# A change to a kernel

A Trainium2 kernel in raw Bass. Each change is traced through the code before it is run; then its result is given, and at the end why.

## The inputs

From the reference program:

~~~python
kernel_name = 'mk_adaln_d1_jaxref_r4_f95c16'
~~~

The reference program's inputs, by name, type and shape:

~~~text
L0_attn_u: float32 [1, 2048, 512]
L0_attn_in_proj_w: float32 [2320, 512]
L0_attn_conv_w: float32 [1280, 4]
L0_attn_conv_b: float32 [1280]
L0_attn_dt_bias: float32 [16]
L0_attn_A_log: float32 [16]
L0_attn_D_skip: float32 [16]
L0_attn_norm_w: float32 [1024]
L0_attn_out_proj_w: float32 [512, 1024]
L0_ffn_w_gate: float32 [512, 2048]
L0_ffn_w_up: float32 [512, 2048]
L0_ffn_w_down: float32 [2048, 512]
L0_c: float32 [1, 512]
L0_wmod: float32 [512, 3072]
~~~

## The kernel

This version passes the check below. Parts that the changes do not touch are left out, as marked.

~~~python
from contextlib import ExitStack
import concourse.bass as bass
from concourse import mybir
F32 = mybir.dt.float32
F32R = mybir.dt.float32r
BF16 = mybir.dt.bfloat16
ALU = mybir.AluOpType
ACT = mybir.ActivationFunctionType
AX = mybir.AxisListType
P = 128
L = 2048
D = 512
DI = 1024
NS = 128
NH = 16
HD = DI // NH
KT = D // P
CT = DI // P
NXBC = CT + 2
DIN = 2 * DI + 2 * NS + NH
TB = 512
NB = L // TB
TT = TB // P
NCH = L // P
EPS = 1e-5
FI = 2048
NIC = FI // 512
TAPS = 4
WP = DIN // 8
NWP = DIN // WP
WORDER = tuple(range(NWP - 1, NWP)) + tuple(range(DI // WP, NWP - 1)) + tuple(range(DI // WP))
NJ = 1 + NXBC + CT
NST = NXBC + CT
# ... lines 34 to 41 left out
def broadcast(ap, shape):
    return ap.broadcast_to(shape)
def three_pass(pe, out, pairs):
    n = len(pairs)
    for i, (lh, ll, rh, rl) in enumerate(pairs):
        pe.matmul(out, lh, rh, start=(i == 0), stop=False)
# ... lines 48 to 53 stand in the diff
        def sem(name):
            if name not in sems:
                sems[name] = ctx.enter_context(nc.semaphore(name))
            return sems[name]
        def sb(name, shape, dt=F32, stack=ctx):
            return stack.enter_context(nc.sbuf_tensor(name, shape, dt))
        xz_dram = nc.dram_tensor("xz_scratch", [NCH, P, NST, P], F32).ap()
        x1_dram = nc.dram_tensor("x1_scratch", [NCH, P, D], F32).ap()
        gT_dram = nc.dram_tensor("gT_scratch", [2, NCH, P, D], F32).ap()
        ident = sb("ident", [P, P])
        upto = sb("upto", [P, P])
        after = sb("after", [P, P])
        after_r = sb("after_r", [P, P], F32R)
        ones = sb("ones", [P, P])
        eps = sb("eps", [P, TT])
# ... lines 69 to 80 stand in the diff
    for i in range(TT):
        ins = dve.bn_stats(stats[:, i, :], x_tiles[:, i, :])
    ins.then_inc(step, 1)
# ... lines 84 to 86 left out
    for i in range(TT):
        ins = dve.bn_aggr(mv[:, i, :], stats[:, i, :])
    ins.then_inc(step, 1)
def inverse_deviation(pool, sem, tag, blk, mv, rstd, neghalf, eps):
    pool.wait_ge(sem(f"{tag}_ln_step"), blk * 2 + 2)
    pool.wait_ge(sem(f"{tag}_xn_ready"), blk * TT + 1)
    pool.tensor_tensor(rstd[:, :], mv[:, :, 1], eps[:, :], ALU.add).then_inc(sem(f"{tag}_rstd"), 1)
    pool.wait_ge(sem(f"{tag}_rstd"), blk * 2 + 1)
    pool.tensor_tensor(rstd[:, :], rstd[:, :], neghalf[:, :], ALU.pow).then_inc(sem(f"{tag}_rstd"), 1)
# ... lines 96 to 113 left out
def split_tile(dve, sem, tag, n, full, high, low):
    view = full.rearrange("p (k t) -> p k t", k=KT)
    dve.wait_ge(sem(f"{tag}_modulated"), n + 3)
# ... lines 117 to 124 stand in the diff
        win_h = sb("win_h", [P, KT, DIN], F32R)
# ... lines 126 to 146 stand in the diff
        rstd = sb("rstd", [P, TT])
        turn_bank = [ps[:, 0, :], ps[:, 1, :]]
        acc_bank = [ps[:, 2 + q, :] for q in range(4)]
        dt_bank = ps[:, 6, :]
        mod_bank = ps[:, 7, :]
# ... lines 152 to 162 left out
        with nc.Block() as block:
            @block.sync
            def _(sp):
                for t in stored:
                    sp.sem_inc(t, 16)
# ... lines 168 to 184 stand in the diff
                        k = slot_of(item)
# ... lines 186 to 189 left out
                        tile_at = NXBC + t if is_z else t
# ... lines 191 to 200 stand in the diff
            def _(pool):
                pool.memset(ones[:, :], 1.0).then_inc(sem("const_made"), 1)
                pool.memset(neghalf[:, :], -0.5)
                pool.memset(eps[:, :], EPS)
                pool.memset(ident[:, :], 0.0).then_inc(sem("const_made"), 1)
                pool.wait_ge(sem("const_made"), 2)
                pool.affine_select(out=ident[:, :], in_=ident[:, :], compare_op=ALU.not_equal, fill=1.0, base=0,
                                   pattern=[[-1, P]], channel_multiplier=1).then_inc(sem("const_made"), 1)
                pool.affine_select(out=upto[:, :], in_=ones[:, :], compare_op=ALU.is_ge, fill=0.0, base=0,
# ... lines 210 to 221 stand in the diff
                dve.sem_inc(sem("p_xn_ready"), 1)
                dve.memset(xraw[:, :, 0:TAPS - 1], 0.0).then_inc(sem("tail_kept"), 1)
                dve.wait_ge(sem("c_silu"), 1)
                dve.tensor_copy(cwide[:, :, :], csilu[:, :].unsqueeze(2).broadcast_to([P, KT, P]))\
                   .then_inc(sem("c_wide"), 1)
                dve.wait_ge(sem("const_made"), 5)
                dve.tensor_copy(after_r[:, :], after[:, :]).then_inc(sem("after_rounded"), 1)
                def keep_columns(n, row):
                    dve.wait_ge(sem("mod_turned"), n + 1)
                    src = dt_bank.rearrange("p (k t) -> p k t", k=KT)[:, :, 0]
                    dve.tensor_scalar(modcol[:, n, :], src, 1.0 if row in (1, 4) else 0.0, None, ALU.add)\
                       .then_inc(sem("mod_column"), 1)
# ... lines 234 to 245 left out
                def convolve(b, t):
# ... lines 247 to 251 left out
                    dve.tensor_scalar(u, xraw[:, t, TAPS - 1:TAPS - 1 + TB], cw[:, t, TAPS - 1:TAPS], cb[:, t:t + 1],
                                      ALU.mult, ALU.add).then_inc(sem("conv_step"), 1)
                    for k in range(TAPS - 1):
                        dve.wait_ge(sem("conv_step"), m * TAPS + k + 1)
                        dve.scalar_tensor_tensor(out=u, in0=xraw[:, t, k:k + TB], scalar=cw[:, t, k:k + 1], in1=u,
                                                 op0=ALU.mult, op1=ALU.add).then_inc(sem("conv_step"), 1)
                def keep_tail(b):
                    dve.wait_ge(sem("conv_step"), (b * NXBC + NXBC) * TAPS)
                    dve.tensor_copy(xraw[:, :, 0:TAPS - 1], xraw[:, :, TB:TB + TAPS - 1])\
# ... lines 261 to 268 stand in the diff
                def split_weights(i):
                    dve.wait_ge(sem("win_high"), i + 1)
# ... lines 271 to 287 stand in the diff
                statistics(0)
                normalise(0, 0)
                normalise(0, 1)
                keep_columns(0, 0)
                keep_columns(1, 1)
                for i in range(TT):
                    split(0, i, 0)
# ... lines 295 to 308 stand in the diff
                act.sem_inc(sem("evacuated"), 3)
# ... lines 310 to 312 left out
                def keep_row(r):
                    act.wait_ge(sem("mod_product"), r + 1)
                    act.activation(modrow[:, r, :], mod_bank, ACT.Copy).then_inc(sem("mod_row"), 1)
                def round_weights(i):
                    act.wait_ge(sem(f"win_loaded{i % 2}"), 16 * (i // 2) + 16)
                    act.activation(win_h[:, :, piece(i)], raw[:, i % 2, :, :], ACT.Copy)\
                       .then_inc(sem("win_high"), 1)
                def modulate(b, i):
                    modulate_tile(act, sem, "p", b * TT + i, turn_bank[i % 2], hT[:, i % 2, :],
# ... lines 322 to 342 left out
                def block_body(b, has_next):
                    for j in range(NJ):
                        evacuate(b, j)
                        if 3 <= j < 3 + NXBC:
# ... lines 347 to 365 stand in the diff
                pe.sem_inc(sem("dt_turned"), 1)
                def mod_row(r):
                    if r >= 1:
                        pe.wait_ge(sem("mod_row"), r)
                    pe.wait_ge(sem(f"wm_loaded{r % 2}"), 16 * (r // 2) + 16)
                    for kt in range(KT):
                        last = pe.matmul(mod_bank, cwide[:, kt, :], wm[:, r % 2, kt, :], start=(kt == 0),
                                         stop=(kt == KT - 1))
                    last.then_inc(sem("mod_product"), 1)
                def turn_row(n, row):
                    pe.wait_ge(sem("mod_row"), row + 1)
                    if n >= 1:
                        pe.wait_ge(sem("mod_column"), n)
                    for kt in range(KT):
                        last = pe.transpose(dt_bank[:, kt * P:(kt + 1) * P], modrow[:, row, kt * P:(kt + 1) * P],
                                            ident[:, :])
                    last.then_inc(sem("mod_turned"), 1)
                def turn(b, i):
                    turn_tile(pe, sem, "p", b * TT + i, xn[:, i % 2, :], turn_bank[i % 2], ident)
                def project(b, j, slot, first):
# ... lines 386 to 389 left out
                        pe.wait_ge(sem("win_low"), pieces_until(c0))
                    if j == 0:
                        pe.wait_ge(sem("p_h_split"), b * TT + TT + 2)
# ... lines 393 to 399 left out
                    three_pass(pe, acc_bank[j % 4],
                               [(win_h[:, kt, c0:c0 + P], win_l[:, kt, c0:c0 + P], *rhs[kt]) for kt in range(KT)])\
                        .then_inc(sem("product_ready"), 1)
                def turn_dt(b):
                    pe.wait_ge(sem("evacuated"), b * NJ + 1 + 3)
                    if isinstance(b, int) and b == 0:
# ... lines 406 to 411 stand in the diff
                def block_body(b, has_next, slot, first=False):
                    for j in range(NJ):
                        project(b, j, slot, first)
                        if j == 2:
# ... lines 416 to 421 stand in the diff
                turn_row(0, 0)
                mod_row(1)
                turn_row(1, 1)
                for i in range(TT):
                    turn(0, i)
                block_body(0, True, 0, first=True)
# ... lines 428 to 464 stand in the diff
        step_l = sb("step_l", [P, NH, P], F32R)
        M = sb("M", [P, 2, NH, P])
# ... lines 467 to 473 left out
        dx = sb("dx", [P, CT, P])
        y1 = sb("y1", [P, CT, P])
        y = sb("y", [P, CT, P])
        y_h = sb("y_h", [P, CT, P], F32R)
        y_l = sb("y_l", [P, CT, P], F32R)
# ... lines 479 to 484 left out
        mv = sb("mv_s", [P, 2, 2])
        rstd = sb("rstd_s", [P, 2])
        xn = sb("xn_s", [P, 2, D])
# ... lines 488 to 490 left out
        seg_bank = [ps[:, 0, :], ps[:, 1, :]]
# ... lines 492 to 495 left out
        out_bank = ps[:, 6, :]
# ... lines 497 to 500 left out
        with nc.Block() as block:
# ... lines 502 to 505 left out
            def load_x(eng, c, r):
                eng.dma_start(xres[:, r, :], one(x_view, c)).then_inc(sem(f"xres_loaded{r}"), 16)
# ... lines 508 to 515 left out
            def chunk_cols(ap, c):
                if isinstance(c, int):
                    return ap[:, c, :]
                return ap[:, bass.ds(c, 1), :].rearrange("p o h -> p (o h)")
            def by_head(ap, width):
                return ap.unsqueeze(2).broadcast_to([P, NH, width])
# ... lines 522 to 530 left out
            def _(sp):
                sp.sem_inc(sem("x1_stored0"), 16)
# ... lines 533 to 550 stand in the diff
                    sp.dma_start(one(gT_dram[1], c), g_l[:, r, :].bitcast(F32)).then_inc(sem(f"g_stored{r}"), 16)
                def store_x1(c, r):
                    sp.wait_ge(sem("x1_made"), c + 1)
                    sp.dma_start(one(x1_dram, c), x1[:, r, :]).then_inc(sem(f"x1_stored{r}"), 16)
# ... lines 555 to 582 left out
            def _(pool):
# ... lines 584 to 597 stand in the diff
                        .then_inc(sem("x1_rstd"), 1)
                    pool.wait_ge(sem("x1_rstd"), c * 2 + 1)
                    pool.tensor_tensor(rstd[:, r:r + 1], rstd[:, r:r + 1], neghalf[:, 0:1], ALU.pow)\
                        .then_inc(sem("x1_rstd"), 1)
                def invert_rms(c):
                    pool.wait_ge(sem("rms_step"), c + 1)
                    pool.tensor_tensor(rms[:, :], rms[:, :], neghalf[:, 0:1], ALU.pow)\
                        .then_inc(sem("rms_inverted"), 1)
                def fade(c):
# ... lines 607 to 613 stand in the diff
                        pool.wait_ge(sem("seg_read"), (c + 2) * 4)
# ... lines 615 to 622 left out
                        invert(c - 1, 1 - r)
# ... lines 624 to 634 stand in the diff
                low_steps(1)
                over_chunks(pool, body)
                invert_rms(NCH - 1)
# ... lines 638 to 696 stand in the diff
                        dve.wait_ge(sem("M_ready"), c * 4)
                    dve.tensor_tensor(cbm[:, :], cb_ps, upto[:, :], ALU.mult).then_inc(sem("cb_masked"), 1)
                def mask_decay(c, r):
                    dve.wait_ge(sem("cb_masked"), c + 1)
                    for g in range(4):
                        dve.wait_ge(sem("seg_exp"), c * 4 + g + 1)
                        m = M[:, r, 4 * g:4 * g + 4, :]
                        dve.tensor_tensor(m, m, cbm[:, :].unsqueeze(1).broadcast_to([P, 4, P]), ALU.mult)\
                           .then_inc(sem("M_ready"), 1)
                def weigh_x(c, r):
                    dve.wait_ge(sem("x_turned"), c + 1)
                    src = pair_flat.rearrange("p (h d) -> p h d", h=NH)
# ... lines 709 to 720 stand in the diff
                        mask_cb(c + 1)
# ... lines 722 to 728 left out
                    dve.wait_ge(sem("state_faded"), c + 1)
                    dve.tensor_tensor(state[:, :], faded[:, :], pair_flat, ALU.add).then_inc(sem("state_made"), 1)
# ... lines 731 to 770 left out
                def centre(c, r):
                    dve.wait_ge(sem("x1_rstd"), c * 2 + 2)
                    dve.tensor_scalar(xn[:, r, :], x1[:, r, :], mv[:, r, 0:1], rstd[:, r:r + 1],
                                      ALU.subtract, ALU.mult).then_inc(sem("x1_centred"), 1)
                def split_g(c, r):
# ... lines 776 to 779 left out
                    dve.tensor_tensor(g_l[:, r, :], g[:, r, :], g_h[:, r, :], ALU.subtract).then_inc(sem("g_low"), 1)
                def finish(c, r):
# ... lines 782 to 785 left out
                    dve.wait_ge(sem(f"x1_stored{r}"), k * 16 + 16)
# ... lines 787 to 798 stand in the diff
                mean_square(NCH - 1)
# ... lines 800 to 802 left out
                centre(NCH - 1, 1)
# ... lines 804 to 821 stand in the diff
                        act.activation(M[:, r, 4 * g:4 * g + 4, :].rearrange("p h l -> p (h l)"), seg_bank[g % 2],
                                       ACT.Exp).then_inc(sem("seg_exp"), 1)
# ... lines 824 to 858 left out
                modulate_g(NCH - 2, 0)
# ... lines 860 to 871 stand in the diff
                      .then_inc(sem("cb_ready"), 1)
                def segments(c, groups, first=False):
                    pe.wait_ge(sem("step_high"), c + 1)
# ... lines 875 to 881 stand in the diff
                            pe.wait_ge(sem("seg_exp"), c * 4 + g - 1)
                        pe.matmul(seg_bank[g % 2], after_r[:, :],
                                  step_h[:, 4 * g:4 * g + 4, :].rearrange("p h l -> p (h l)"), start=True, stop=False)
                        pe.matmul(seg_bank[g % 2], after_r[:, :],
                                  step_l[:, 4 * g:4 * g + 4, :].rearrange("p h l -> p (h l)"), start=False, stop=True)\
                          .then_inc(sem("seg_read"), 1)
                def turn_x(c, r, first=False):
# ... lines 889 to 894 left out
                    if not (isinstance(c, int) and c <= 1):
                        pe.wait_ge(sem("rms_step"), c - 1)
# ... lines 897 to 903 stand in the diff
                    for kt in range(KT):
                        last = pe.transpose(out_bank[:, kt * P:(kt + 1) * P], xn[:, r, kt * P:(kt + 1) * P], ident[:, :])
                    last.then_inc(sem("x1_turned"), 1)
                def square_sum(c):
                    pe.wait_ge(sem("squares_summed"), c + 1)
                    pe.matmul(ss_ps, ysum[:, :], ones[:, 0:1], start=True, stop=True).then_inc(sem("rms_ready"), 1)
                def body(c, r, prev, prev2, nxt):
                    pe.wait_ge(sem("x_weighed"), c + 1)
# ... lines 912 to 923 left out
                    pe.wait_ge(sem("off_scaled"), c + 1)
# ... lines 925 to 960 left out
def ffn_stage(nc, sem, sb0, ps, w_gu, w_down, x1_dram, gT_dram, out, modrow):
    with ExitStack() as st:
        def sb(name, shape, dt=F32):
            return sb0(name, shape, dt, st)
# ... lines 965 to 967 left out
        RING = 3
# ... lines 969 to 972 left out
        raw = sb("ffn_raw", [P, RING, 1024])
# ... lines 974 to 982 left out
        first = sb("first", [P, 2, TB], BF16)
# ... lines 984 to 992 left out
        with nc.Block() as block:
            @block.sync
            def _(sp):
                with sp.Fori(0, NN) as N:
                    for p in range(6):
                        sp.wait_ge(sem("piece_split"), N * 6 + p + 1)
                        if p < 4:
                            src = w_gu[bass.ds(N % NIC, 1), p, :, :].rearrange("o p n -> p (o n)")
                        else:
                            src = w_down[bass.ds(N % NIC, 1), p - 4, :, :].rearrange("o p n -> p (o n)")
# ... lines 1003 to 1038 left out
            def flat(ap):
                return ap.rearrange("p a k q -> p (a k q)")
# ... lines 1041 to 1075 left out
            def _(dve):
# ... lines 1077 to 1080 left out
                def split_down(N):
                    for p in (4, 5):
# ... lines 1083 to 1085 left out
                        dst = slice((p - 4) * 2, (p - 4) * 2 + 2)
# ... lines 1087 to 1233 left out
~~~

## The check

Each version is built for the chip and then run in the instruction-level simulator with its race detector on. The run must end, and the outputs must be finite and agree with the reference within bounds. A version can fail by a data race, a semaphore race, a deadlock, NaN or inf, wrong values, a read of memory that it has not written, or a refusal by the build. The simulator fills memory that was never written with NaN and refuses most reads of bytes that still belong to an earlier tile.

## Change 1, to the kernel above

~~~diff
--- before.py
+++ after.py
@@ -48,6 +48,20 @@
         pe.matmul(out, lh, rl, start=False, stop=False)
         last = pe.matmul(out, ll, rh, start=False, stop=(i == n - 1))
     return last
+class Mixer:
+    def __init__(self, nc, sb):
+        self.wo_h = sb("wo_h", [P, CT, D], F32R)
+        self.wo_h_at = nc.sbuf_top
+        self.wo_l = sb("wo_l", [P, CT, D], F32R)
+        self.wo_l_at = nc.sbuf_top
+        self.dA_h = sb("dA_h", [P, NCH, NH], F32R)
+        self.dA_l = sb("dA_l", [P, NCH, NH], F32R)
+        decays = sb("decays", [P, 2, NCH, NH])
+        self.decays_at = nc.sbuf_top
+        self.grown = decays[:, 0, :, :]
+        self.whole = decays[:, 1, :, :]
+        self.dt_left = sb("dt_left", [P, NCH, NH])
+        self.dskip = sb("dskip", [P, CT])
 def build(nc, x, w_in, w_out, conv_w, conv_b, dt_bias, a_log, d_skip, norm_w, w_gu, w_down, c, w_mod, out):
     with ExitStack() as ctx:
         sems = {}
@@ -69,12 +83,18 @@
         neghalf = sb("neghalf", [P, TT])
         modrow = sb("modrow", [P, 6, D])
         modcol = sb("modcol", [P, 4, KT])
-        dt_raw = sb("dt_raw", [P, NCH, NH])
+        dt = sb("dt", [P, NCH, NH])
         ps = ctx.enter_context(nc.psum_tensor("ps", [P, 8, 512], F32))
-        project_stage(nc, sem, sb, ps, x, w_in, conv_w, conv_b, dt_bias, c, w_mod, xz_dram,
-                      ident, upto, after, after_r, ones, neghalf, eps, modrow, modcol, dt_raw)
-        scan_stage(nc, sem, sb, ps, x, w_out, a_log, d_skip, norm_w, xz_dram, x1_dram, gT_dram,
-                   ident, upto, after, after_r, ones, neghalf, eps, modrow, modcol, dt_raw)
+        def over(name, shape, place, dt=F32):
+            return nc.alloc_sbuf_tensor_at(name, shape, dt, offset=place)
+        with ExitStack() as mixer:
+            mx = Mixer(nc, lambda name, shape, dt=F32: mixer.enter_context(nc.sbuf_tensor(name, shape, dt,
+                                                                                          side="right")))
+            project_stage(nc, sem, sb, ps, x, w_in, w_out, conv_w, conv_b, dt_bias, a_log, d_skip, norm_w, c, w_mod,
+                          xz_dram, ident, upto, after, after_r, ones, neghalf, eps, modrow, modcol, dt, mx,
+                          over)
+            scan_stage(nc, sem, sb, ps, x, xz_dram, x1_dram, gT_dram, ident, upto, after_r, ones, neghalf, eps,
+                       modcol, dt, mx)
         ffn_stage(nc, sem, sb, ps, w_gu, w_down, x1_dram, gT_dram, out, modrow)
 def tile_statistics(dve, sem, tag, blk, x_tiles, stats, mv, idle):
     step = sem(f"{tag}_ln_step")
@@ -117,8 +137,8 @@
     dve.tensor_copy(high, view).then_inc(sem(f"{tag}_h_high"), 1)
     dve.wait_ge(sem(f"{tag}_h_high"), n + 1)
     dve.tensor_tensor(low, view, high, ALU.subtract).then_inc(sem(f"{tag}_h_split"), 1)
-def project_stage(nc, sem, sb0, ps, x, w_in, conv_w, conv_b, dt_bias, c, w_mod, xz_dram,
-                  ident, upto, after, after_r, ones, neghalf, eps, modrow, modcol, dt_raw):
+def project_stage(nc, sem, sb0, ps, x, w_in, w_out, conv_w, conv_b, dt_bias, a_log, d_skip, norm_w, c, w_mod,
+                  xz_dram, ident, upto, after, after_r, ones, neghalf, eps, modrow, modcol, dt, mx, over):
     with ExitStack() as st:
         def sb(name, shape, dt=F32):
             return sb0(name, shape, dt, st)
@@ -126,21 +146,34 @@
         win_l = sb("win_l", [P, KT, DIN], F32R)
         raw = sb("win_raw", [P, 2, KT, WP])
         hT_h = sb("hT_h", [P, 2, KT, TB], F32R)
+        steps_at = nc.sbuf_base - 2 * KT * TB * 4
         hT_l = sb("hT_l", [P, 2, KT, TB], F32R)
-        xblk = sb("xblk", [P, TT, D])
-        xn = sb("xn", [P, 2, D])
-        hT = sb("hT", [P, 2, D])
+        wm = over("wm", [P, 2, KT, D], mx.wo_h_at)
+        xblk = over("xblk", [P, TT, D], mx.wo_l_at)
+        xn = over("xn", [P, 2, D], mx.wo_l_at + TT * D * 4)
+        hT = over("hT", [P, 2, D], mx.wo_l_at + (TT + 2) * D * 4)
         xraw = sb("xraw", [P, NXBC, TAPS - 1 + TB])
         conv = sb("conv", [P, 2, TB])
         stage = sb("stage", [P, 6, TB])
-        wm = sb("wm", [P, 2, KT, D])
         dtT = sb("dtT", [P, TB])
         cw = sb("cw", [P, NXBC, TAPS])
         cb = sb("cb", [P, NXBC])
         dtb = sb("dtb", [P, NH])
         ccol = sb("ccol", [P, KT])
         csilu = sb("csilu", [P, KT])
-        cwide = sb("cwide", [P, KT, P])
+        cwide = over("cwide", [P, KT, P], mx.decays_at)
+        nw = sb("nw", [P, CT])
+        alog = sb("alog", [P, NH])
+        arow = sb("arow", [P, NH])
+        NC = NCH * NH
+        steps = over("steps", [P, 8, NC], steps_at)
+        neg, na, e, t1, d, z, q, ln = (steps[:, k, :] for k in range(8))
+        more = over("more", [P, 2, NC], steps_at + 2 * KT * TB * 4)
+        dA = more[:, 0, :]
+        left = more[:, 1, :]
+        raw_flat = raw[:, :, :, :].rearrange("p s k w -> p s (k w)")
+        wo_raw = raw_flat[:, :, 0:D]
+        wo_s = raw_flat[:, :, D:2 * D]
         idle = sb("idle", [P, 1])
         stats = sb("stats", [P, TT, 6])
         mv = sb("mv", [P, TT, 2])
@@ -168,17 +201,14 @@
                 sp.dma_start(ccol[:, :], c).then_inc(sem("c_loaded"), 16)
                 for r in range(2):
                     sp.dma_start(wm[:, r, :, :], w_mod[:, :, r * D:(r + 1) * D]).then_inc(sem(f"wm_loaded{r}"), 16)
-                for dst, src in ((cw[:, :, :], conv_w), (cb[:, :], conv_b), (dtb[:, :], dt_bias)):
+                for dst, src in ((cw[:, :, :], conv_w), (cb[:, :], conv_b), (dtb[:, :], dt_bias), (alog[:, :], a_log),
+                                 (nw[:, :], norm_w), (mx.dskip[0:HD, :], d_skip[0]), (mx.dskip[HD:P, :], d_skip[1])):
                     sp.dma_start(dst, src).then_inc(sem("params_loaded"), 16)
                 for i in range(NWP):
                     if i >= 2:
                         sp.wait_ge(sem("win_low"), i - 1)
                     sp.dma_start(raw[:, i % 2, :, :], w_in[:, :, piece(i)])\
                       .then_inc(sem(f"win_loaded{i % 2}"), 16)
-                for r in range(2, 4):
-                    sp.wait_ge(sem("mod_product"), r - 1)
-                    sp.dma_start(wm[:, r % 2, :, :], w_mod[:, :, r * D:(r + 1) * D])\
-                      .then_inc(sem(f"wm_loaded{r % 2}"), 16)
                 with sp.Fori(0, NB) as b:
                     for item in made:
                         is_z, t = item
@@ -191,10 +221,6 @@
                         sp.dma_start(
                             xz_dram[bass.ds(b * TT, TT), :, tile_at, :].rearrange("c p t -> p c t"),
                             stage[:, k, :].rearrange("p (c t) -> p c t", c=TT)).then_inc(stored[k], 16)
-                for r in range(4, 6):
-                    sp.wait_ge(sem("mod_product"), r - 1)
-                    sp.dma_start(wm[:, r % 2, :, :], w_mod[:, :, r * D:(r + 1) * D])\
-                      .then_inc(sem(f"wm_loaded{r % 2}"), 16)
                 for t in stored:
                     sp.wait_ge(t, 16 + 16 * (NST // 6) * NB)
             @block.gpsimd
@@ -210,12 +236,32 @@
                                    pattern=[[1, P]], channel_multiplier=-1).then_inc(sem("const_made"), 1)
                 pool.affine_select(out=after[:, :], in_=ones[:, :], compare_op=ALU.is_gt, fill=0.0, base=0,
                                    pattern=[[-1, P]], channel_multiplier=1).then_inc(sem("const_made"), 1)
-                with pool.Fori(0, NB) as b:
+                def load_x(b):
                     pool.wait_ge(sem("p_xn_ready"), b * TT + 1)
-                    pool.dma_start(xblk[:, :, :],
-                                   x[bass.ds(b * TT, TT), :, :].rearrange("t p d -> p t d"))\
+                    pool.dma_start(xblk[:, :, :], x[bass.ds(b * TT, TT), :, :].rearrange("t p d -> p t d"))\
                         .then_inc(sem("x_loaded"), 16)
+                def load_wm(r):
+                    pool.wait_ge(sem("mod_product"), r - 1)
+                    pool.dma_start(wm[:, r % 2, :, :], w_mod[:, :, r * D:(r + 1) * D])\
+                        .then_inc(sem(f"wm_loaded{r % 2}"), 16)
+                load_x(0)
+                inverse_deviation(pool, sem, "p", 0, mv, rstd, neghalf, eps)
+                load_x(1)
+                pool.wait_ge(sem("win_low"), NWP - 2)
+                load_wm(2)
+                load_wm(3)
+                inverse_deviation(pool, sem, "p", 1, mv, rstd, neghalf, eps)
+                load_wm(4)
+                load_wm(5)
+                with pool.Fori(2, NB) as b:
+                    load_x(b)
                     inverse_deviation(pool, sem, "p", b, mv, rstd, neghalf, eps)
+                for t in range(CT):
+                    if t >= 2:
+                        pool.wait_ge(sem("wo_split"), t - 1)
+                    else:
+                        pool.wait_ge(sem("win_low"), NWP)
+                    pool.dma_start(wo_raw[:, t % 2, :], w_out[t]).then_inc(sem(f"wo_loaded{t % 2}"), 16)
             @block.vector
             def _(dve):
                 dve.sem_inc(sem("p_h_split"), 2)
@@ -261,8 +307,8 @@
                        .then_inc(sem("tail_kept"), 1)
                 def add_dt_bias(b):
                     dve.wait_ge(sem("dt_turned"), b + 2)
-                    dve.tensor_tensor(dt_raw[:, bass.ds(b * TT, TT), :] if not isinstance(b, int) else
-                                      dt_raw[:, b * TT:(b + 1) * TT, :],
+                    dve.tensor_tensor(dt[:, bass.ds(b * TT, TT), :] if not isinstance(b, int) else
+                                      dt[:, b * TT:(b + 1) * TT, :],
                                       dt_bank.rearrange("p (t c) -> p t c", t=TT)[:, :, P - NH:P],
                                       dtb[:, :].unsqueeze(1).broadcast_to([P, TT, NH]), ALU.add)\
                        .then_inc(sem("dt_kept"), 1)
@@ -271,17 +317,73 @@
                     cols = piece(i)
                     dve.tensor_tensor(win_l[:, :, cols], raw[:, i % 2, :, :], win_h[:, :, cols], ALU.subtract)\
                        .then_inc(sem("win_low"), 1)
+                link = [0]
+                def linked(ins):
+                    link[0] += 1
+                    ins.then_inc(sem("dve_link"), 1)
+                    dve.wait_ge(sem("dve_link"), link[0])
+                def set_gate(row):
+                    size, sign = modrow[:, 0, :], modrow[:, 3, :]
+                    linked(dve.scalar_tensor_tensor(out=size, in0=row, scalar=-1.0, in1=row, op0=ALU.mult, op1=ALU.max))
+                    linked(dve.tensor_scalar(sign, row, 0.0, 2.0, ALU.is_ge, ALU.mult))
+                    linked(dve.tensor_scalar(sign, sign, -1.0, None, ALU.add))
+                    linked(dve.scalar_tensor_tensor(out=row, in0=size, scalar=0.25, in1=sign, op0=ALU.max,
+                                                    op1=ALU.mult))
+                flat_dt = dt[:, :, :].rearrange("p c h -> p (c h)")
+                def softplus_exponent():
+                    dve.wait_ge(sem("dt_kept"), NB)
+                    linked(dve.tensor_scalar(neg, flat_dt, -1.0, None, ALU.mult))
+                    dve.tensor_tensor(na, flat_dt, neg, ALU.min).then_inc(sem("dt_neg"), 1)
+                def softplus_ratio():
+                    dve.wait_ge(sem("dt_exp"), 1)
+                    dve.tensor_scalar(t1, e, 1.0, None, ALU.add).then_inc(sem("dt_one"), 1)
+                    dve.wait_ge(sem("dt_one"), 1)
+                    linked(dve.tensor_scalar(d, t1, 1.0, None, ALU.subtract))
+                    linked(dve.tensor_scalar(z, d, 0.0, None, ALU.is_equal))
+                    linked(dve.tensor_tensor(d, d, z, ALU.add))
+                    linked(dve.reciprocal(q, d))
+                    linked(dve.tensor_tensor(q, q, e, ALU.mult))
+                def softplus_end():
+                    dve.wait_ge(sem("dt_ln"), 1)
+                    linked(dve.tensor_tensor(q, q, ln, ALU.mult))
+                    linked(dve.tensor_tensor(z, z, e, ALU.mult))
+                    linked(dve.tensor_tensor(q, q, z, ALU.add))
+                    linked(dve.scalar_tensor_tensor(out=flat_dt, in0=flat_dt, scalar=0.0, in1=q, op0=ALU.max,
+                                                    op1=ALU.add))
+                    by_chunk = dA.rearrange("p (c h) -> p c h", h=NH)
+                    dve.scalar_tensor_tensor(out=by_chunk, in0=dt[:, :, :], scalar=-1.0,
+                                             in1=arow[:, :].unsqueeze(1).broadcast_to([P, NCH, NH]),
+                                             op0=ALU.mult, op1=ALU.mult).then_inc(sem("dA_made"), 1)
+                    dve.wait_ge(sem("dA_made"), 1)
+                    linked(dve.tensor_copy(mx.dA_h[:, :, :], by_chunk))
+                    dve.tensor_tensor(mx.dA_l[:, :, :], by_chunk, mx.dA_h[:, :, :], ALU.subtract)
+                def weights_out():
+                    dve.wait_ge(sem("mod_product"), 6)
+                    dve.wait_ge(sem("p_xn_turned"), NB * TT + 2)
+                    dve.wait_ge(sem("p_h_split"), NB * TT + 2)
+                    for t in range(CT):
+                        dve.wait_ge(sem(f"wo_loaded{t % 2}"), 16 * (t // 2) + 16)
+                        linked(dve.scalar_tensor_tensor(out=wo_s[:, t % 2, :], in0=wo_raw[:, t % 2, :],
+                                                        scalar=nw[:, t:t + 1], in1=modrow[:, 2, :],
+                                                        op0=ALU.mult, op1=ALU.mult))
+                        linked(dve.tensor_copy(mx.wo_h[:, t, :], wo_s[:, t % 2, :]))
+                        dve.tensor_tensor(mx.wo_l[:, t, :], wo_s[:, t % 2, :], mx.wo_h[:, t, :], ALU.subtract)\
+                           .then_inc(sem("wo_split"), 1)
                 def block_body(b, has_next, slot):
                     for t in range(NXBC):
                         if has_next and t == 0:
                             statistics(b + 1)
                         if has_next and t in (1, 3, 6, 8):
                             normalise(b + 1, (1, 3, 6, 8).index(t))
+                        if isinstance(b, int) and b == 0 and t < NWP - TT:
+                            split_weights(TT + t)
                         convolve(b, t)
                         if t == 2:
                             add_dt_bias(b)
                         if has_next and t in (5, 8, 9):
                             split(b + 1, (5, 8, 9).index(t), slot)
+                        if not has_next and t in (3, 5, 7):
+                            (softplus_exponent, softplus_ratio, softplus_end)[(3, 5, 7).index(t)]()
                     keep_tail(b)
                     if has_next:
                         split(b + 1, 3, slot)
@@ -295,14 +397,19 @@
                     if i + 2 < TT:
                         normalise(0, i + 2)
                     split_weights(i)
-                for i in range(TT, NWP):
-                    split_weights(i)
-                dve.wait_ge(sem("params_loaded"), 48)
-                with dve.Fori(0, NB - 1) as b:
+                dve.wait_ge(sem("params_loaded"), 7 * 16)
+                block_body(0, True, 1)
+                keep_columns(2, 3)
+                dve.wait_ge(sem("mod_row"), 6)
+                set_gate(modrow[:, 2, :])
+                keep_columns(3, 4)
+                set_gate(modrow[:, 5, :])
+                with dve.Fori(1, NB - 1) as b:
                     block_body(b, True, (b + 1) % 2)
                 block_body(NB - 1, False, None)
-                keep_columns(2, 3)
-                keep_columns(3, 4)
+                weights_out()
+                dve.wait_ge(sem("decays_exp"), 3)
+                dve.tensor_tensor(mx.dt_left[:, :, :].rearrange("p c h -> p (c h)"), flat_dt, left, ALU.mult)
             @block.scalar
             def _(act):
                 act.sem_inc(sem("p_modulated"), 2)
@@ -347,19 +454,34 @@
                             activate(b, j - 3)
                         if has_next and j in (4, 7, 10, 13):
                             modulate(b + 1, (j - 4) // 3)
+                        if isinstance(b, int) and b == 0:
+                            if j < NWP - TT:
+                                round_weights(TT + j)
+                            if j in (10, 12, 16, 18):
+                                keep_row(2 + (10, 12, 16, 18).index(j))
+                        if not has_next and j == 7:
+                            act.activation(arow[:, :], alog[:, :], ACT.Exp)
+                            act.wait_ge(sem("dt_neg"), 1)
+                            act.activation(e, na, ACT.Exp).then_inc(sem("dt_exp"), 1)
+                        if not has_next and j == 9:
+                            act.wait_ge(sem("dt_one"), 1)
+                            act.activation(ln, t1, ACT.Ln).then_inc(sem("dt_ln"), 1)
+                    if not has_next:
+                        act.wait_ge(sem("decay_sums"), 1)
+                        for dst, src in ((mx.grown.rearrange("p c h -> p (c h)"), turn_bank[0][:, 0:NC]),
+                                         (left, turn_bank[0][:, NC:2 * NC]),
+                                         (mx.whole.rearrange("p c h -> p (c h)"), turn_bank[1][:, 0:NC])):
+                            act.activation(dst, src, ACT.Exp).then_inc(sem("decays_exp"), 1)
                 keep_row(0)
                 keep_row(1)
                 act.wait_ge(sem("mod_column"), 2)
                 for i in range(TT):
                     modulate(0, i)
                     round_weights(i)
-                for i in range(TT, NWP):
-                    round_weights(i)
-                with act.Fori(0, NB - 1) as b:
+                block_body(0, True)
+                with act.Fori(1, NB - 1) as b:
                     block_body(b, True)
                 block_body(NB - 1, False)
-                for r in range(2, 6):
-                    keep_row(r)
             @block.tensor
             def _(pe):
                 pe.sem_inc(sem("p_xn_turned"), 2)
@@ -406,6 +528,7 @@
                         pe.wait_ge(sem("mod_column"), 2)
                     else:
                         pe.wait_ge(sem("dt_kept"), b)
+                        pe.wait_ge(sem("mod_column"), 4)
                     for i in range(TT):
                         last = pe.transpose(dt_bank[:, i * P:(i + 1) * P], dtT[:, i * P:(i + 1) * P], ident[:, :])
                     last.then_inc(sem("dt_turned"), 1)
@@ -416,6 +539,20 @@
                             turn_dt(b)
                         if has_next and j in (3, 6, 9, 12):
                             turn(b + 1, (j - 3) // 3)
+                        if first:
+                            if j in (9, 11, 15, 17):
+                                mod_row(2 + (9, 11, 15, 17).index(j))
+                            if j == 13:
+                                pe.wait_ge(sem("dt_kept"), 1)
+                                turn_row(2, 3)
+                        if not has_next and j == 14:
+                            pe.wait_ge(sem("dA_made"), 1)
+                            pe.matmul(turn_bank[0][:, 0:NC], upto[:, :], dA, start=True, stop=True)
+                            pe.matmul(turn_bank[0][:, NC:2 * NC], after[:, :], dA, start=True, stop=True)
+                            pe.matmul(turn_bank[1][:, 0:NC], ones[:, :], dA, start=True, stop=True)\
+                              .then_inc(sem("decay_sums"), 1)
+                    if first:
+                        turn_row(3, 4)
                 pe.wait_ge(sem("c_wide"), 1)
                 mod_row(0)
                 pe.wait_ge(sem("const_made"), 5)
@@ -428,37 +565,11 @@
                 with pe.Fori(1, NB - 1) as b:
                     block_body(b, True, b % 2)
                 block_body(NB - 1, False, (NB - 1) % 2)
-                for r in range(2, 6):
-                    mod_row(r)
-                    if r in (3, 4):
-                        if r == 3:
-                            pe.wait_ge(sem("dt_kept"), NB)
-                        turn_row(r - 1, r)
-def scan_stage(nc, sem, sb0, ps, x, w_out, a_log, d_skip, norm_w, xz_dram, x1_dram, gT_dram,
-               ident, upto, after, after_r, ones, neghalf, eps, modrow, modcol, dt_raw):
+def scan_stage(nc, sem, sb0, ps, x, xz_dram, x1_dram, gT_dram, ident, upto, after_r, ones, neghalf, eps,
+               modcol, dt, mx):
     with ExitStack() as st:
         def sb(name, shape, dt=F32):
             return sb0(name, shape, dt, st)
-        NC = NCH * NH
-        wo_h = sb("wo_h", [P, CT, D], F32R)
-        wo_l = sb("wo_l", [P, CT, D], F32R)
-        wo_raw = sb("wo_raw", [P, 2, D])
-        nw = sb("nw", [P, CT])
-        dskip = sb("dskip", [P, CT])
-        alog = sb("alog", [P, NH])
-        arow = sb("arow", [P, NH])
-        small = sb("small", [P, 8, NC])
-        dt = sb("dt", [P, NCH, NH])
-        dA = sb("dA", [P, NCH, NH])
-        dA_h = sb("dA_h", [P, NCH, NH], F32R)
-        dA_l = sb("dA_l", [P, NCH, NH], F32R)
-        grown = sb("grown", [P, NCH, NH])
-        left = sb("left", [P, NCH, NH])
-        whole = sb("whole", [P, NCH, NH])
-        dt_left = sb("dt_left", [P, NCH, NH])
-        ga = sb("ga", [P, D])
-        ga_t = sb("ga_t", [P, D])
-        ga_s = sb("ga_s", [P, 2, D])
         xz = sb("xz", [P, 2, NST, P])
         xres = sb("xres", [P, 2, D])
         step_h = sb("step_h", [P, NH, P], F32R)
@@ -533,18 +644,10 @@
                 sp.sem_inc(sem("x1_stored1"), 16)
                 sp.sem_inc(sem("g_stored0"), 32)
                 sp.sem_inc(sem("g_stored1"), 32)
-                sp.dma_start(alog[:, :], a_log).then_inc(sem("scan_params"), 16)
-                sp.dma_start(nw[:, :], norm_w).then_inc(sem("scan_params"), 16)
-                for half in range(2):
-                    sp.dma_start(dskip[half * HD:(half + 1) * HD, :], d_skip[half]).then_inc(sem("scan_params"), 16)
                 for c_ in range(2):
                     load_xbc(sp, c_, c_)
                     load_z(sp, c_, c_)
                     load_x(sp, c_, c_)
-                for t in range(CT):
-                    if t >= 2:
-                        sp.wait_ge(sem("wo_scaled"), t - 1)
-                    sp.dma_start(wo_raw[:, t % 2, :], w_out[t]).then_inc(sem(f"wo_loaded{t % 2}"), 16)
                 def store_g(c, r):
                     sp.wait_ge(sem("g_low"), c + 1)
                     sp.dma_start(one(gT_dram[0], c), g_h[:, r, :].bitcast(F32)).then_inc(sem(f"g_stored{r}"), 16)
@@ -584,14 +687,14 @@
                 pool.memset(state[:, :], 0.0).then_inc(sem("state_made"), 1)
                 def skip_part(c, r):
                     pool.wait_ge(sem(f"xbc_loaded{r}"), turn(c, r) * 16 + 16)
-                    pool.tensor_tensor(dx[:, :, :], xz[:, r, 0:CT, :], dskip[:, :].unsqueeze(2).broadcast_to([P, CT, P]),
+                    pool.tensor_tensor(dx[:, :, :], xz[:, r, 0:CT, :], mx.dskip[:, :].unsqueeze(2).broadcast_to([P, CT, P]),
                                        ALU.mult).then_inc(sem("dx_made"), 1)
                 def high_steps(c):
                     pool.tensor_tensor(step_h[:, :, :], upto[:, :].unsqueeze(1).broadcast_to([P, NH, P]),
-                                       by_head(chunk_cols(dA_h, c), P), ALU.mult).then_inc(sem("step_high"), 1)
+                                       by_head(chunk_cols(mx.dA_h, c), P), ALU.mult).then_inc(sem("step_high"), 1)
                 def low_steps(c):
                     pool.tensor_tensor(step_l[:, :, :], upto[:, :].unsqueeze(1).broadcast_to([P, NH, P]),
-                                       by_head(chunk_cols(dA_l, c), P), ALU.mult).then_inc(sem("step_low"), 1)
+                                       by_head(chunk_cols(mx.dA_l, c), P), ALU.mult).then_inc(sem("step_low"), 1)
                 def invert(c, r):
                     pool.wait_ge(sem("x1_step"), c * 2 + 2)
                     pool.tensor_tensor(rstd[:, r:r + 1], mv[:, r, 1:2], eps[:, 0:1], ALU.add)\
@@ -607,7 +710,7 @@
                     pool.wait_ge(sem("state_made"), c + 1)
                     pool.tensor_tensor(faded[:, :].rearrange("p (h d) -> p h d", h=NH),
                                        state[:, :].rearrange("p (h d) -> p h d", h=NH),
-                                       by_head(chunk_cols(whole, c), HD), ALU.mult).then_inc(sem("state_faded"), 1)
+                                       by_head(chunk_cols(mx.whole, c), HD), ALU.mult).then_inc(sem("state_faded"), 1)
                 def body(c, r, prev, prev2, nxt):
                     further = nxt and not (isinstance(c, int) and c == NCH - 2)
                     if further:
@@ -624,11 +727,8 @@
                     if nxt:
                         pool.wait_ge(sem("skip_added"), c + 1)
                         skip_part(c + 1, 1 - r)
-                pool.wait_ge(sem("scan_params"), 64)
                 skip_part(0, 0)
-                pool.wait_ge(sem("dA_split"), 2)
                 low_steps(0)
-                pool.wait_ge(sem("whole_made"), 1)
                 fade(0)
                 pool.wait_ge(sem("seg_read"), 4)
                 high_steps(1)
@@ -638,59 +738,9 @@
                 invert(NCH - 1, 1)
             @block.vector
             def _(dve):
-                link = [0]
-                def linked(ins):
-                    link[0] += 1
-                    ins.then_inc(sem("scan_link"), 1)
-                    dve.wait_ge(sem("scan_link"), link[0])
-                raw = dt_raw[:, :, :].rearrange("p c h -> p (c h)")
-                neg, na, e, t, d, z, q, sp_ = (small[:, k, :] for k in range(8))
-                linked(dve.tensor_scalar(neg, raw, -1.0, None, ALU.mult))
-                dve.tensor_tensor(na, raw, neg, ALU.min).then_inc(sem("dt_neg"), 1)
-                dve.wait_ge(sem("dt_exp"), 1)
-                dve.tensor_scalar(t, e, 1.0, None, ALU.add).then_inc(sem("dt_one"), 1)
-                dve.wait_ge(sem("dt_one"), 1)
-                linked(dve.tensor_scalar(d, t, 1.0, None, ALU.subtract))
-                linked(dve.tensor_scalar(z, d, 0.0, None, ALU.is_equal))
-                linked(dve.tensor_tensor(d, d, z, ALU.add))
-                linked(dve.reciprocal(q, d))
-                linked(dve.tensor_tensor(q, q, e, ALU.mult))
-                dve.wait_ge(sem("dt_ln"), 1)
-                linked(dve.tensor_tensor(q, q, sp_, ALU.mult))
-                linked(dve.tensor_tensor(z, z, e, ALU.mult))
-                linked(dve.tensor_tensor(q, q, z, ALU.add))
-                linked(dve.scalar_tensor_tensor(out=dt[:, :, :].rearrange("p c h -> p (c h)"), in0=raw, scalar=0.0,
-                                                in1=q, op0=ALU.max, op1=ALU.add))
-                dve.wait_ge(sem("a_exp"), 1)
-                dve.scalar_tensor_tensor(out=dA[:, :, :], in0=dt[:, :, :], scalar=-1.0,
-                                         in1=arow[:, :].unsqueeze(1).broadcast_to([P, NCH, NH]),
-                                         op0=ALU.mult, op1=ALU.mult).then_inc(sem("dA_made"), 1)
-                dve.wait_ge(sem("dA_made"), 1)
-                dve.tensor_copy(dA_h[:, :, :], dA[:, :, :]).then_inc(sem("dA_split"), 1)
-                dve.wait_ge(sem("dA_split"), 1)
-                dve.tensor_tensor(dA_l[:, :, :], dA[:, :, :], dA_h[:, :, :], ALU.subtract).then_inc(sem("dA_split"), 1)
-                def set_gate(dst, tmp, row):
-                    linked(dve.scalar_tensor_tensor(out=dst, in0=row, scalar=-1.0, in1=row, op0=ALU.mult, op1=ALU.max))
-                    linked(dve.tensor_scalar(tmp, row, 0.0, 2.0, ALU.is_ge, ALU.mult))
-                    linked(dve.tensor_scalar(tmp, tmp, -1.0, None, ALU.add))
-                    linked(dve.scalar_tensor_tensor(out=dst, in0=dst, scalar=0.25, in1=tmp, op0=ALU.max, op1=ALU.mult))
-                def weights_out():
-                    set_gate(ga[:, :], ga_t[:, :], modrow[:, 2, :])
-                    linked(dve.tensor_copy(ga_s[:, 0, :], modrow[:, 5, :]))
-                    set_gate(modrow[:, 5, :], ga_t[:, :], ga_s[:, 0, :])
-                    dve.wait_ge(sem("scan_params"), 64)
-                    for t_ in range(CT):
-                        dve.wait_ge(sem(f"wo_loaded{t_ % 2}"), 16 * (t_ // 2) + 16)
-                        dve.scalar_tensor_tensor(out=ga_s[:, t_ % 2, :], in0=wo_raw[:, t_ % 2, :],
-                                                 scalar=nw[:, t_:t_ + 1], in1=ga[:, :], op0=ALU.mult, op1=ALU.mult)\
-                           .then_inc(sem("wo_scaled"), 1)
-                        dve.wait_ge(sem("wo_scaled"), t_ + 1)
-                        scaled = ga_s[:, t_ % 2, :]
-                        linked(dve.tensor_copy(wo_h[:, t_, :], scaled))
-                        linked(dve.tensor_tensor(wo_l[:, t_, :], scaled, wo_h[:, t_, :], ALU.subtract))
                 def first_steps():
                     dve.tensor_tensor(step_h[:, :, :], upto[:, :].unsqueeze(1).broadcast_to([P, NH, P]),
-                                      by_head(dA_h[:, 0, :], P), ALU.mult).then_inc(sem("step_high"), 1)
+                                      by_head(mx.dA_h[:, 0, :], P), ALU.mult).then_inc(sem("step_high"), 1)
                 def mask_cb(c):
                     dve.wait_ge(sem("cb_ready"), c + 1)
                     if not (isinstance(c, int) and c == 0):
@@ -709,12 +759,12 @@
                     dve.tensor_tensor(xdt[:, r, :].rearrange("p (h d) -> p h d", h=NH), src,
                                       by_head(chunk_cols(dt, c), HD), ALU.mult)
                     dve.tensor_tensor(xdl[:, :].rearrange("p (h d) -> p h d", h=NH), src,
-                                      by_head(chunk_cols(dt_left, c), HD), ALU.mult).then_inc(sem("x_weighed"), 1)
+                                      by_head(chunk_cols(mx.dt_left, c), HD), ALU.mult).then_inc(sem("x_weighed"), 1)
                 def body(c, r, prev, prev2, nxt):
                     dve.wait_ge(sem("off_ready"), c + 1)
                     dve.tensor_tensor(yoff[:, :].rearrange("p (h d) -> p h d", h=NH),
                                       pair_flat.rearrange("p (h d) -> p h d", h=NH),
-                                      by_head(chunk_cols(grown, c), HD), ALU.mult).then_inc(sem("off_scaled"), 1)
+                                      by_head(chunk_cols(mx.grown, c), HD), ALU.mult).then_inc(sem("off_scaled"), 1)
                     if prev:
                         low_y(c - 1)
                     if nxt:
@@ -787,12 +837,9 @@
                     dve.scalar_tensor_tensor(out=x1[:, r, :], in0=out_bank, scalar=rms[:, 0:1], in1=xres[:, r, :],
                                              op0=ALU.mult, op1=ALU.add).then_inc(sem("x1_made"), 1)
                 first_steps()
-                dve.wait_ge(sem("decays_exp"), 1)
-                linked(dve.tensor_tensor(dt_left[:, :, :], dt[:, :, :], left[:, :, :], ALU.mult))
                 weigh_x(0, 0)
                 mask_cb(0)
                 mask_decay(0, 0)
-                weights_out()
                 over_chunks(dve, body)
                 low_y(NCH - 1)
                 sum_squares(NCH - 1)
@@ -804,18 +851,6 @@
                 split_g(NCH - 1, 1)
             @block.scalar
             def _(act):
-                na, e, t, sp_ = (small[:, k, :] for k in (1, 2, 3, 7))
-                act.wait_ge(sem("scan_params"), 64)
-                act.activation(arow[:, :], alog[:, :], ACT.Exp).then_inc(sem("a_exp"), 1)
-                act.wait_ge(sem("dt_neg"), 1)
-                act.activation(e, na, ACT.Exp).then_inc(sem("dt_exp"), 1)
-                act.wait_ge(sem("dt_one"), 1)
-                act.activation(sp_, t, ACT.Ln).then_inc(sem("dt_ln"), 1)
-                act.wait_ge(sem("decay_sums"), 1)
-                flat = lambda a: a[:, :, :].rearrange("p c h -> p (c h)")
-                act.activation(flat(grown), seg_bank[0][:, 0:NC], ACT.Exp)
-                act.activation(flat(left), seg_bank[0][:, NC:2 * NC], ACT.Exp).then_inc(sem("decays_exp"), 1)
-                act.activation(flat(whole), seg_bank[1][:, 0:NC], ACT.Exp).then_inc(sem("whole_made"), 1)
                 def decay(c, r, groups):
                     for g in groups:
                         act.wait_ge(sem("seg_read"), c * 4 + g + 1)
@@ -860,12 +895,6 @@
                 modulate_g(NCH - 1, 1)
             @block.tensor
             def _(pe):
-                pe.wait_ge(sem("dA_made"), 1)
-                flat = dA[:, :, :].rearrange("p c h -> p (c h)")
-                pe.matmul(seg_bank[0][:, 0:NC], upto[:, :], flat, start=True, stop=True)
-                pe.matmul(seg_bank[0][:, NC:2 * NC], after[:, :], flat, start=True, stop=True)
-                pe.matmul(seg_bank[1][:, 0:NC], ones[:, :], flat, start=True, stop=True)\
-                  .then_inc(sem("decay_sums"), 1)
                 def cb(c, r):
                     pe.wait_ge(sem(f"xbc_loaded{r}"), turn(c, r) * 16 + 16)
                     pe.matmul(cb_ps, xz[:, r, CT, :], xz[:, r, CT + 1, :], start=True, stop=True)\
@@ -875,7 +904,6 @@
                     pe.wait_ge(sem("step_low"), c + 1)
                     for g in groups:
                         if first:
-                            pe.wait_ge(sem("whole_made"), 1)
                             if g >= 2:
                                 pe.wait_ge(sem("seg_exp"), g - 1)
                         else:
@@ -897,7 +925,7 @@
                     pe.transpose(bt_ps, xz[:, r, CT, :], ident[:, :]).then_inc(sem("b_turned"), 1)
                 def project_out(c):
                     pe.wait_ge(sem("y_low"), c + 1)
-                    three_pass(pe, out_bank, [(y_h[:, t, :], y_l[:, t, :], wo_h[:, t, :], wo_l[:, t, :])
+                    three_pass(pe, out_bank, [(y_h[:, t, :], y_l[:, t, :], mx.wo_h[:, t, :], mx.wo_l[:, t, :])
                                               for t in range(CT)]).then_inc(sem("out_ready"), 1)
                 def turn_x1(c, r):
                     pe.wait_ge(sem("x1_centred"), c + 1)
~~~

### Trace

1. The hunks in order, without judgement.
 - `Mixer`: right-side buffers `wo_h`, `wo_l`, `dA_h`, `dA_l`, `decays`, `dt_left`, `dskip`, and the places `wo_h_at`, `wo_l_at`, `decays_at`.
 - `build`: `dt_raw` becomes `dt`; `over` places a tensor at a fixed offset.
 - `project_stage` buffers: `wm` over `wo_h`; `xblk`, `xn`, `hT` over `wo_l`; `cwide` over `decays`; `steps`, `more` over `hT_h`, `hT_l`; `wo_raw`, `wo_s` over `win_raw`.
 - Sync queue: seven parameter loads; loads of `wm` 2 to 5 leave it.
 - Pool queue: `load_x`, `load_wm`, blocks 0 and 1 peeled, a wait on `win_low`, then the `w_out` loads.
 - Vector queue: `linked`, `set_gate`, softplus, `weights_out`; pieces 4 to 7 of `split_weights` move into block 0.
 - Scalar queue: `round_weights` 4 to 7, `keep_row` 2 to 5 and the exponentials move into block bodies.
 - Tensor queue: `mod_row` 2 to 5, `turn_row`, decay sums in `turn_bank`.
 - `scan_stage`: the preparation and its waits (`scan_params`, `dA_split`, `whole_made`, `decays_exp`) go; reads move to `mx`.

2. Places and sizes. `wo_h` is 8·512·4 = 16384 bytes, and `wm` is 2·4·512·4 = 16384. `xblk` 8192, `xn` 4096 and `hT` 4096 make 16384, the size of `wo_l`. `decays` is 2·16·16·4 = 2048, and `cwide` is 4·128·4 = 2048. Each overlay fits its host.

3. Does the space suffice? Right side: 16384·2 + 1024·2 + 2048 + 1024 + 32 = 37920. Common: five matrices 2560, `eps` and `neghalf` 32, `modrow` 12288, `modcol` 64, `dt` 1024, together 15968. Project: `win_h` and `win_l` 74240, `win_raw` 9280, `hT_h` and `hT_l` 32768, `xraw` 20600, `conv` 4096, `stage` 12288, `dtT` 2048, small ones about 604, together 155924. The total is 209812. The Trainium skill's SBUF page gives about 208 KiB usable, 212992 bytes. About 3 KB remain, enough for padding of the small tensors.

4. Do `steps` and `more` hit live data? `steps` is 8·256·4 = 8192 bytes, which is slot 0 of `hT_h`; `more` is 2048 bytes in slot 0 of `hT_l`. Block 3 uses slot 3 % 2 = 1. The first write, in `softplus_exponent`, follows `dve.wait_ge(sem("dt_kept"), NB)`; the fourth `dt_kept` needs `dt_turned` of block 3, which the tensor queue makes after project(3, 0) to (3, 2). TensorE matmuls complete in program order, so block 2's reads of slot 0 have ended. This closes.

5. Pool prologue, with numbers. DIN = 2048 + 256 + 16 = 2320, WP = 290, NWP = 8, TT = 4. The queue runs `load_x(0)`, `inverse_deviation(... 0 ...)`, `load_x(1)`, `pool.wait_ge(sem("win_low"), NWP - 2)`, `load_wm(2)`, `load_wm(3)`, `inverse_deviation(... 1 ...)`. The wait asks for `win_low` >= 6.
 `load_x(1)` asks `p_xn_ready` >= 5: one from `dve.sem_inc(sem("p_xn_ready"), 1)` plus four normalised tiles of block 0. It is met in the vector prologue.

6. Who makes `win_low`? Only `split_weights(i)`, by one each. There is no initial credit in the printed lines: the sync queue's reload of slot 0 for i = 2 waits for `win_low` >= 1, the true count of one release, and the last wait is for NWP = 8.
 The vector prologue runs `split_weights(i)` for i = 0 to 3, so `win_low` = 4. The old loop over `range(TT, NWP)` is gone; pieces 4 to 7 come only inside `block_body(0, True, 1)`.

7. Vector block 0 by hand.
 - t = 0: `statistics(1)`, then `split_weights(TT + t)` = piece 4, `win_low` = 5, then `convolve(0, 0)`.
 - t = 1: the body first has `if has_next and t in (1, 3, 6, 8): normalise(b + 1, ...)`, so `normalise(1, 0)`. Only after it stands the line that calls `split_weights(5)`, which would make `win_low` = 6.
 The question is whether `normalise(1, 0)` can run before the pool passes its wait for 6.

8. What `normalise(1, 0)` needs. Its body is among the lines left out. The printed `inverse_deviation` makes `rstd` for a block on the pool: it waits `p_ln_step` >= blk·2 + 2, adds `eps`, raises to `neghalf`, and increments `p_rstd` twice, to 4 for block 1. `rstd` is a single [P, TT] buffer, overwritten per block. The normalisation of block 1's first tile therefore has to take the values of the second pair of increments, so it has to wait for the pool; without such a wait the read would be unordered against the pool's write.
 That pair comes after `load_wm(3)` in the pool queue, behind the wait for `win_low` >= 6.

9. The cycle. The vector queue stands at `normalise(1, 0)` with `win_low` = 5, waiting for `p_rstd` = 4. The pool stands at `win_low` >= 6 with `p_rstd` = 2. Piece 5 is behind the vector engine's wait in program order, and VectorE is strict FIFO. No other engine increments either semaphore. Had the sixth split stood before `normalise`, or had the wait asked for 5, the chain would open; neither is printed.
 Can the sixth increment come from elsewhere? `split_weights` is called in two places only, the prologue and block 0. No.

10. Does something fail earlier? In the prologue, mod rows 0 and 1 use `wm` loads still on the sync queue; `cwide` waits `c_silu`. Weight pieces 4 and 5 reload slots after `win_low` >= 3 and 4, which the prologue gives. The overlays are first reused long after this point. `round_weights(4)` sits at j = 0 on the scalar queue, and `evacuate` there asks for the product. Product j = 0 needs piece 7, first in `WORDER`. The x block 1 load overwrites `xblk` only after the fourth tile of block 0 is normalised. Nothing found.

11. The remaining places, briefly. `turn_row(2, 3)` at j = 13 waits `dt_kept` >= 1 and `mod_row` >= 4; `turn_dt` for later blocks waits `mod_column` >= 4, so `dt_bank` stays ordered with `keep_columns`. `weights_out` overwrites `wm` after `mod_product` >= 6, and `xn` and `hT` after `p_xn_turned` and `p_h_split` reach their last counts. `arow` is written on the scalar queue ahead of `dt_ln`, and `alog` is ordered through the convolutions, which follow `params_loaded` 112. These would only matter past the block.

12. Weighing. The cycle of steps 7 to 9 is met in block 0, on every schedule, since both parties are in-order queues. Its one unprinted link is the wait for `rstd` in `normalise`, which the data flow demands. Nothing earlier points to a build refusal or race. The forecast is a hang: vector engine and pool wait on each other, and the scalar and tensor queues then starve.

Verdict before the run: it deadlocks (chance of passing: 4 in 100).

### Result

The version deadlocked.

~~~text
DeadlockException: Deadlock detected!
simulate(): machine quiescent with 6 timeline(s) still parked — deadlock:
  Core 0: DVE waits for PL, PL waits for DVE.
  The program has branches, so an instruction said to be still to come may never run.
  Core 0: DVE is stuck at I-418 (EventSemaphore, just before kernel.py:119): p_rstd (Sem119) is 2 and must be >= 4. PL I-280 (TensorTensor, kernel.py:113) would add 1, but comes 4 instructions after I-274, where PL is stuck; 3 more instructions would add to it.
  Core 0: PL is stuck at I-274 (EventSemaphore, just before kernel.py:245): win_low (Sem112) is 5 and must be >= 6. DVE I-421 (TensorTensor, kernel.py:318) would add 1, but comes 2 instructions after I-418, where DVE is stuck; 2 more instructions would add to it.
  Core 0: ACT is stuck at I-1167 (Activation, kernel.py:425): win_loaded1 (Sem111) is 48 and must be >= 64. SP I-88 (DMACopy, kernel.py:210) would add 16, but SP is stuck at it.
  Core 0: SP is stuck at I-88 (DMACopy, kernel.py:210): win_low (Sem112) is 5 and must be >= 6. DVE I-421 (TensorTensor, kernel.py:318) would add 1, but comes 2 instructions after I-418, where DVE is stuck; 2 more instructions would add to it.
  Core 0: PE is stuck at I-1708 (EventSemaphore, just before kernel.py:125): p_xn_ready (Sem116) is 5 and must be >= 6. DVE I-419 (TensorScalarPtr, kernel.py:119) would add 1, but comes 1 instruction after I-418, where DVE is stuck; 7 more instructions would add to it.
~~~

## Trying a fix

Steps 7 to 9 found it: DVE parks on `p_rstd` 2 of 4, PL on `win_low` 5 of 6. SP wants the same 6, ACT waits behind SP, and PE wants `p_xn_ready` 6. Block 1's `inverse_deviation` must precede PL's `win_low` wait, which can stay at 6.

~~~diff
--- before.py
+++ after.py
@@ -248,8 +248,8 @@
                 inverse_deviation(pool, sem, "p", 0, mv, rstd, neghalf, eps)
                 load_x(1)
+                inverse_deviation(pool, sem, "p", 1, mv, rstd, neghalf, eps)
                 pool.wait_ge(sem("win_low"), NWP - 2)
                 load_wm(2)
                 load_wm(3)
-                inverse_deviation(pool, sem, "p", 1, mv, rstd, neghalf, eps)
                 load_wm(4)
                 load_wm(5)
~~~

`statistics(1)` comes before `normalise(1, 0)`, so the pool can bring `p_rstd` to 4; piece 5 then brings `win_low` to 6 and frees pool and sync. Row 2 of `wm` is first needed at tensor j = 9, long after vector t = 1. No count or byte changes. The risk is a fault hidden so far in the overlays or the moved row products; the recounted waits there close, though left-out lines remain. Chance of passing: 80 in 100.

The patched version stopped with an error in the simulator.

~~~text
RuntimeError: Attempt to update semaphore #107 wm_loaded0 in software dma but it must start at 0 and instead its value is 16
~~~

### A second try, on top of the first

The first fault is gone: a software DMA is now issued behind the old cycle, and a fault that the cycle hid shows. The message says that `wm_loaded0` must be 0 when software DMA first updates it, but it is 16. The sync queue's load of row 0 gave those 16. The change moved rows 2 to 5 to `load_wm` on the Pool queue and kept the names, so row 2 meets `wm_loaded0` at 16, and row 3 would meet `wm_loaded1` at 16. The Trainium skill's DMA page also asks for a dedicated semaphore that is 0 at first DMA use. The Pool loads need their own pair, and `mod_row` must wait on it with a count of 16 for rows 2 and 3 and 32 for rows 4 and 5. `x_loaded` and both `wo_loaded` are raised by Pool alone in the printed lines.

~~~diff
--- before.py
+++ after.py
@@ -244,5 +244,5 @@
                     pool.wait_ge(sem("mod_product"), r - 1)
                     pool.dma_start(wm[:, r % 2, :, :], w_mod[:, :, r * D:(r + 1) * D])\
-                        .then_inc(sem(f"wm_loaded{r % 2}"), 16)
+                        .then_inc(sem(f"wm_reloaded{r % 2}"), 16)
                 load_x(0)
                 inverse_deviation(pool, sem, "p", 0, mv, rstd, neghalf, eps)
@@ -490,5 +490,8 @@
                     if r >= 1:
                         pe.wait_ge(sem("mod_row"), r)
-                    pe.wait_ge(sem(f"wm_loaded{r % 2}"), 16 * (r // 2) + 16)
+                    if r < 2:
+                        pe.wait_ge(sem(f"wm_loaded{r % 2}"), 16)
+                    else:
+                        pe.wait_ge(sem(f"wm_reloaded{r % 2}"), 16 * (r // 2))
                     for kt in range(KT):
                         last = pe.matmul(mod_bank, cwide[:, kt, :], wm[:, r % 2, kt, :], start=(kt == 0),
~~~

Each semaphore of the new pair starts at 0 and has one issuing queue. `mod_product` still keeps every reload behind the reads of its slot, and rows 2 to 5 wait for 16, 16, 32 and 32. Two more semaphores bring the risk of the semaphore limit, though the printed numbers stay near 119. The moved products, softplus and overlays beyond this point have not yet run, and a third fault among them is the larger risk. Chance of passing: 80 in 100.

The patched version passed the check.

The patched version passed, so the recounted overlays and row products hold in the simulator; it was not run on a chip. Both faults are cured, and the `win_low` wait still asks for 6. It gives up issuing rows 2 and 3 of `wm` ahead of block 1's `inverse_deviation`. Placing `split_weights(TT + t)` before `normalise` is another place for the first fault; no run tested it.

## Why change 1 failed

Two rules decide the case. From the code and the first message: an in-order queue cannot reach an increment behind its own unmet wait. From the second message: a semaphore that software DMA updates must start at 0 there, so Pool cannot take over one that the sync queue has raised and left above 0.

The earlier kernel had no `win_low` wait on Pool, and its Vector prologue split pieces 4 to 7 before the block loop. Its sync queue also loaded every row of `wm`, so each of those semaphores stayed with one issuer.

A chip would hang on the cycle too (not run): the Trainium skill's page on debugging hangs names unsatisfiable semaphore waits as a cause.

The trace in hindsight. Steps 7 to 9 decided the first run, and their counts hold. Step 8 rested on the left-out body of `normalise`; I-418 confirms its wait for `p_rstd` >= 4. Step 10 took `evacuate` from left-out lines; ACT was parked at the load wait of `round_weights(7)`, so it had passed j = 0.

Step 1 notes that loads 2 to 5 of `wm` leave the sync queue, but no later step asks what that does to `wm_loaded0` and `wm_loaded1`. That second fault lay behind the cycle and showed in the first try's run. The patched version went through the places of step 11 and passed, and the space total of step 3 raised no refusal.

To carry over. When a new wait is put into an in-order queue, as between the peeled trips here, count the waited semaphore up to the point where the queue that raises it first needs a result issued after that wait. Here the sixth split lay behind a wait for block 1's deviation. When a load moves to Pool from another queue, check also that its semaphore is still at 0 when Pool's software DMA first updates it.
